# A change to a kernel

A Trainium2 kernel in raw Bass. Each change is traced through the code before it is run; then its result is given, and at the end why.

## The inputs

From the reference program:

~~~python
kernel_name = 'mk_decoder_postln_d2_seqx_r4_a55b09'
~~~

The reference program's inputs, by name, type and shape:

~~~text
x: float32 [4, 1024, 256]
ctx_1024: float32 [4, 77, 256]
L0_attn_rel_pos: float32 [1]
L0_attn_Wq: float32 [256, 256]
L0_attn_Wk: float32 [256, 256]
L0_attn_Wv: float32 [256, 256]
L0_attn_Wo: float32 [256, 256]
L0_xattn_W_out: float32 [256, 256]
L0_xattn_b_out: float32 [256]
L0_ffn_router_w: float32 [256, 64]
L0_ffn_router_b: float32 [64]
L0_ffn_w1: float32 [64, 256, 64]
L0_ffn_b1: float32 [64, 64]
L0_ffn_w2: float32 [64, 64, 256]
L0_ffn_b2: float32 [64, 256]
L0_ffn_sw1: float32 [2, 256, 512]
L0_ffn_sb1: float32 [2, 512]
L0_ffn_sw2: float32 [2, 512, 256]
L0_ffn_sb2: float32 [2, 256]
L1_attn_w_q: float32 [64, 256]
L1_attn_w_k: float32 [64, 256]
L1_attn_w_v: float32 [64, 256]
L1_attn_w_o: float32 [256, 64]
L1_attn_gate: float32 [1]
L1_attn_memory: float32 [64, 64]
L1_attn_memory_norm: float32 [64]
L1_xattn_W_q: float32 [256, 256]
L1_xattn_W_k: float32 [256, 256]
L1_xattn_W_v: float32 [256, 256]
L1_xattn_W_o: float32 [256, 256]
L1_xattn_b_o: float32 [256]
L1_ffn_router_w: float32 [8, 256]
L1_ffn_w_gate: float32 [8, 512, 256]
L1_ffn_w_up: float32 [8, 512, 256]
L1_ffn_w_down: float32 [8, 256, 512]
~~~

## The kernel

This version passes the check below. Parts that the changes do not touch are left out, as marked.

~~~python
from contextlib import ExitStack
import numpy as np
import concourse.bass as bass
from concourse import mybir
F32 = mybir.dt.float32
ALU = mybir.AluOpType
ACT = mybir.ActivationFunctionType
AX = mybir.AxisListType
P = 128
NB, SEQ, DM = 4, 1024, 256
NT = NB * SEQ
KC = DM // P
# ... lines 13 to 18 left out
STEPS = SEQ // P
# ... lines 20 to 22 left out
E1, H1, K1 = 8, 512, 2
# ... lines 24 to 28 left out
UNITS = ES * HS // P
# ... lines 30 to 37 left out
        self.place, turn = {}, {r: 0 for r in rings}
        for job, ring in jobs:
# ... lines 40 to 43 left out
def take(nc, sems, name):
    sems.append(nc.alloc_semaphore(name))
# ... lines 46 to 56 left out
class SharedExperts:
    def __init__(self, nc, ctx, sems):
        def sb(name, shape):
            return ctx.enter_context(nc.sbuf_tensor(f"shared_{name}", shape, F32))
# ... lines 61 to 108 left out
class Rest:
    def __init__(self, nc, ctx, link):
        self.nc, self.link, self.begun = nc, link, False
        self.ones = ctx.enter_context(nc.sbuf_tensor("rest_ones", [P, 2, NB], F32))
    def __call__(self, pool):
        step = Step(pool, self.link)
        if not self.begun:
            self.begun = True
# ... lines 117 to 123 stand in the diff
        for stage, ahead, part in sequence:
            if 0 <= n - ahead < STEPS:
                order.append((stage, n - ahead, part))
    return order
def with_units(order):
    behind = {("wout", STEPS - 1, 1): 2, ("x2t", STEPS - 1, 1): 1, ("rt", STEPS - 1, 0): 2, ("rank", STEPS - 1, 0): 1,
              ("b2", STEPS - 1, 1): 2}
    out, unit = [], 0
    for job in order:
        out.append(job)
        for _ in range(behind.get(job, 0)):
            out.append(("unit", unit, 0))
            unit += 1
    assert unit == UNITS
    return out
def with_late(order):
    behind = [("x0t", 0, 1), ("sig", 0, 0)]
    for i in range(4):
        behind += [("x1t", i, 1), ("q", i, 1), ("mx", i, 1), ("mx", i, 3)]
    behind = behind[:STEPS * K0 + 1 - LATE - 3]
    out, n = [], STEPS * K0 + 1 - len(behind)
    for job in order:
        out.append(job)
        if job in behind:
# ... lines 148 to 153 stand in the diff
    ("wo", 1, 0), ("wo", 1, 1), ("put", 3, 0), ("v", 0, 0), ("v", 0, 1), ("ln1", 1, 0),
    ("wout", 2, 0), ("wout", 2, 1), ("cwt", 3, 0), ("put", 3, 1), ("qk", 0, 0), ("x1t", 1, 0), ("x1t", 1, 1),
    ("mx", 1, 0), ("ln2", 2, 0), ("qk", 0, 1), ("b2", 3, 0), ("b2", 3, 1), ("mx", 1, 1), ("res", 1, 0), ("put", 3, 2),
    ("qk", 0, 2), ("x2t", 2, 0), ("x2t", 2, 1), ("mx", 1, 2), ("put", 3, 3), ("qk", 0, 3), ("mx", 1, 3), ("put", 3, 4),
    ("kt", 0, 0), ("ret", 0, 0), ("kt", 0, 1), ("put", 3, 5), ("mt", 1, 0), ("rt", 2, 0), ("put", 3, 6), ("put", 3, 7),
    ("sc", 1, 0), ("mix", 0, 0), ("top", 2, 0), ("ret", 0, 1), ("pv", 1, 0), ("sc", 1, 1), ("mix", 0, 1), ("up", 0, 0),
    ("rank", 2, 0), ("sc", 1, 2), ("pv", 1, 1), ("sc", 1, 3), ("pv", 1, 2), ("pv", 1, 3),
]
SEQUENCE1 = [
    ("kvt", 1, 0), ("mt", 3, 0), ("wo", 2, 0), ("wo", 2, 1), ("sc", 3, 0), ("ln2", 4, 0), ("num", 1, 0), ("num", 1, 1),
    ("rank", 5, 0), ("sc", 3, 1), ("x2t", 4, 0), ("ln1", 2, 0), ("x2t", 4, 1), ("pv", 3, 0), ("sc", 3, 2), ("pv", 3, 1),
    ("put", 5, 0), ("x1t", 2, 0), ("x1t", 2, 1), ("rt", 4, 0), ("top", 4, 0), ("sc", 3, 3), ("pv", 3, 2), ("q", 2, 0),
    ("pv", 3, 3), ("q", 2, 1), ("x0t", 0, 0), ("x0t", 0, 1), ("mx", 2, 0), ("wout", 3, 0), ("mx", 2, 1), ("lqk", 0, 0),
    ("up", 1, 0), ("sig", 0, 0), ("mx", 2, 2), ("lv", 0, 0), ("ct", 1, 0), ("tri", 0, 0), ("tri", 0, 1), ("mx", 2, 3),
    ("wout", 3, 1),
]
def attention_phase(nc, sems, shared, layer, d, src, src_t, dst, dst_t, experts, prefetch, lists, slots, weights, page_ends,
# ... lines 171 to 177 stand in the diff
    E = experts
    R, K = (R0, K0) if first else (R1, K1)
    TS = NB * P
    with ExitStack() as ctx:
        def sb(name, shape, dt=F32):
            return ctx.enter_context(nc.sbuf_tensor(f"{name}_{layer}", shape, dt))
# ... lines 184 to 186 left out
        psum = {k: ctx.enter_context(nc.psum_tensor(f"bank{k}_{layer}", [P, 512], F32)) for k in range(4)}
        psum["w"] = wide
# ... lines 189 to 196 left out
        wout = sb("wout", [P, KC, DM])
        bout = sb("bout", [P, DM])
        router = sb("router", [P, KC, E])
        half = sb("half", [P, NB])
        eps = sb("eps", [P, NB])
        minus = sb("minus", [P, NB])
# ... lines 203 to 208 left out
        mv = sb("mv", [P, 2, NB, 2])
        rs = sb("rs", [P, 2, 4, NB])
# ... lines 211 to 219 left out
        x2t = sb("x2t", [P, KC, TS])
        lg = sb("lg", [P, NB, E])
        ex = sb("ex", [P, NB, E])
        top8 = sb("top8", [P, NB, 8])
        tsum = sb("tsum", [P, 2, NB])
        nmax = sb("nmax", [P, NB])
        before = sb("before", [P, P])
# ... lines 227 to 232 left out
        late = sb("late", [P, NB, E])
# ... lines 234 to 237 left out
        place = sb("place", [P, NB, E])
        slot = sb("slot", [P, NB, K])
        if first:
# ... lines 241 to 261 left out
            rest = sb("rest", [P, NB, E])
# ... lines 263 to 266 left out
        else:
# ... lines 268 to 280 left out
            sig = sb("sig", [P, 2, 2, P])
# ... lines 282 to 302 left out
        mv_done = [sem("mv1_done"), sem("mv2_done")]
        rstd = [sem("rstd1"), sem("rstd2")]
# ... lines 305 to 320 left out
        else:
            gate_exp = sem("gate_exp")
            sig_done = sem("sig_done")
            comb_done = sem("comb_done")
        def filled(eng, job):
# ... lines 326 to 331 stand in the diff
        def empties(ins, job):
            ins.then_inc(free[plan.place[job][0]], 1)
        def col(t):
            return t.rearrange("(c p) n -> p c n", p=P)
        def blanks(i):
# ... lines 337 to 343 left out
        others = [(causal[:], d["causal"]), (wout[:], col(d["wout"])), (bout[:], d["bout"]), (router[:], col(d["router"])),
                  (before[:], d["before"]), (ones_sq[:], d["ones_sq"])]
        context = (ctx_t, d["ctx_t"].rearrange("b (c p) n -> p b c n", p=P))
        if first:
# ... lines 348 to 352 left out
            loads += [(wo[:], col(d["wo"])),
                      (router_b[:], d["router_b"].broadcast_to([P, E])), (b2[:], d["b2"]),
# ... lines 355 to 373 left out
        def _(sp):
# ... lines 375 to 399 left out
            for n in range(STEPS + 3 if first else 0):
                for k, at in clearing(n):
                    sp.dma_start(lists[at * CLEAR * R0:(at + 1) * CLEAR * R0, :].rearrange("(p t) n -> p t n", p=P),
                                 zero[:].unsqueeze(1).broadcast_to([P, CLEAR * R0 // P, DM])).then_inc(blank[k], 16)
# ... lines 404 to 414 left out
                if 0 <= n - 2 < STEPS:
                    emptied(sp, ("x2t", n - 2, 0))
                    emptied(sp, ("x2t", n - 2, 1))
                    for b in range(NB):
                        at = b * SEQ + (n - 2) * P
                        sp.dma_start(dst_t[:, at:at + P].rearrange("(c p) n -> p c n", p=P),
                                     x2t[:, :, b * P:(b + 1) * P]).then_inc(sent_cols, 16)
# ... lines 422 to 436 left out
                if 0 <= n - 2 < STEPS:
# ... lines 438 to 440 left out
                    sp.dma_start(route[n - 2, 0], place[:].rearrange("p b e -> p (b e)")).then_inc(sent_place, 16)
# ... lines 442 to 457 left out
            if first:
                sp.wait_ge(sent_cols, 64 * STEPS)
                sp.wait_ge(sent_place, 16 * STEPS)
                sp.wait_ge(sent_cw, 16 * STEPS)
# ... lines 462 to 475 stand in the diff
            begin_here(pool)
            nc.gpsimd.memset(half[:], -0.5)
            nc.gpsimd.memset(minus[:], -1.0)
            nc.gpsimd.memset(eps[:], LN_EPS).then_inc(pool_ready, 1)
# ... lines 480 to 484 left out
            if first:
                for n in range(ES):
                    nc.gpsimd.tensor_tensor(b2[:], b2[:], sb2[0:E, n], ALU.add).then_inc(pool_ready, 1)
                    pool.wait_ge(pool_ready, POOL_READY - 1 + n)
            for stage, i, part_no in order:
                if stage == "late":
                    late_on_pool(pool, i)
                if stage == "ln1":
                    norm_scale(0, i)
                if stage == "ln1" and not first:
                    pool.wait_ge(x1_done, NB * (i + 1))
                    if i >= ahead:
                        emptied(pool, ("wout", i - ahead, 1))
# ... lines 498 to 504 stand in the diff
                        pool.wait_ge(blank[i], 16 * len(blanks(i)))
                    elif part_no > 2 or i >= STEPS - 2:
                        shared.rest(pool)
                    b, at = part_no // 2, 4 * (part_no % 2)
                    for k in range(at, at + 4):
                        pool.indirect_dma_start(
                            out=lists, out_offset=bass.IndirectOffsetOnAxis(ap=slots[:, b, i, k:k + 1], axis=0),
                            in_=z2[i % 3][:, b, :], in_offset=None).then_inc(scattered[i % 3], 16)
# ... lines 513 to 519 stand in the diff
                                out=lists, out_offset=bass.IndirectOffsetOnAxis(ap=slots[:, b, i, k:k + 1], axis=0),
                                in_=x2[:, i % 2, b, :], in_offset=None).then_inc(scattered[i % 2], 16)
            if first:
                pool.wait_ge(blank[STEPS - 1], 16 * len(blanks(STEPS - 1)))
        @block.scalar
        def _(act):
# ... lines 526 to 533 left out
            for job in order:
                stage, i, p = job
                pair = slice(2 * p, 2 * p + 2)
                if stage == "unit":
# ... lines 538 to 544 left out
                if stage in ("x0t", "x1t", "x2t"):
                    out = {"x0t": xt, "x1t": x1t, "x2t": x2t}[stage]
                    ps = filled(act, job)
                    if stage == "x2t" and first and i:
# ... lines 549 to 565 left out
                if stage == "q":
                    move(qt[:, p], filled(act, job)[:], job)
                if stage == "mt":
                    move(peak_t[:], filled(act, job)[:], job)
                if stage == "sc":
                    ps = filled(act, job)
                    empties(nc.scalar.activation(pt[0:CTX, p % 2].rearrange("k (j n) -> k j n", j=4), ps[0:CTX],
                                                 ACT.Exp, scale=score_scale), job)
                if stage == "rt":
                    act.wait_ge(lg_done, i + 1)
                    nc.scalar.activation(ex[:], lg[:], ACT.Exp).then_inc(ex_done, 1)
                if stage == "cwt":
                    ps = filled(act, job)
                    move(cwt[:], ps[0:E], job)
                if stage == "ln1":
                    act.wait_ge(rstd[0], i + 1)
                    for b in range(NB):
# ... lines 583 to 593 stand in the diff
        @block.vector
        def _(dve):
            step = Step(dve, shared.dve_step)
            made = [0]
            def make(ins):
# ... lines 599 to 601 left out
            def norm_sums(which, job, z, residual):
                stage, i, p = job
                if first or stage == "wout":
                    of = slice(2 * p, 2 * p + 2)
                    numbers = (2 * p, 2 * p + 1)
                else:
                    of = slice(p, NB, 2)
                    numbers = (p, p + 2)
                ps = filled(dve, job)
                empties(nc.vector.tensor_tensor(z[:, of], ps[:].rearrange("p (b n) -> p b n", b=2), residual[:, of],
                                                ALU.add), job)
                emptied(dve, job)
                nc.vector.bn_stats(stats[:, which, numbers[0]], z[:, numbers[0]])
                step(nc.vector.bn_stats(stats[:, which, numbers[1]], z[:, numbers[1]]))
                nc.vector.bn_aggr(mv[:, which, numbers[0]], stats[:, which, numbers[0]])
                nc.vector.bn_aggr(mv[:, which, numbers[1]], stats[:, which, numbers[1]]).then_inc(mv_done[which], 1)
# ... lines 618 to 672 left out
            for job in order:
# ... lines 674 to 678 left out
                if stage == "res":
                    dve.wait_ge(x1_done, NB * (i + 1))
                    nc.vector.tensor_tensor(x1b[:, i % ahead], x[:, i % 2], bout[:].unsqueeze(1).broadcast_to([P, NB, DM]),
                                            ALU.add).then_inc(x1b_done, 1)
# ... lines 683 to 758 left out
                if stage == "pv":
# ... lines 760 to 765 left out
                    for h in range(2):
                        ins = nc.vector.tensor_tensor(
                            ratio[:].rearrange("p (c t h e) -> p h c t e", c=KC, t=4, h=2)[:, h],
                            turned[:].rearrange("p (c h t e) -> p h c t e", c=KC, h=2, t=4)[:, h, :, :, 0:XD],
                            rden[:].rearrange("p (c h t) -> p h c t", c=KC, h=2)[:, h].unsqueeze(3)
                            .broadcast_to([P, KC, 4, XD]), ALU.mult)
# ... lines 772 to 774 left out
                if stage == "rt":
                    ps = filled(dve, job)
                    logits = ps[:, 0:NB * E].rearrange("p (b e) -> p b e", b=NB)
                    if first:
                        empties(nc.vector.tensor_tensor(lg[:], logits, router_b[:].unsqueeze(1)
                                                        .broadcast_to([P, NB, E]), ALU.add), job)
# ... lines 781 to 783 left out
                    step(nc.vector.tensor_reduce(nmax[:], lg[:], AX.X, ALU.max))
                    nc.vector.tensor_tensor(lg[:], lg[:], nmax[:].unsqueeze(2).broadcast_to([P, NB, E]),
                                            ALU.subtract).then_inc(lg_done, 1)
                if stage == "top":
                    dve.wait_ge(ex_done, i + 1)
# ... lines 789 to 797 stand in the diff
                    step(nc.vector.tensor_scalar(chosen[:], rest[:], 0.0, None, ALU.is_lt))
                    step(nc.vector.tensor_tensor(rest[:], chosen[:], ex[:], ALU.mult))
                    if i:
                        dve.wait_ge(sent_cw, 16 * i)
                    nc.vector.tensor_tensor(cw[:], rest[:], tsum[:, 1].unsqueeze(2).broadcast_to([P, NB, E]),
                                            ALU.mult).then_inc(cw_done, 1)
                    for b in range(NB):
                        ins = nc.vector.tensor_tensor(counts[:, b + 1], counts[:, b], chosen[:, b], ALU.add)
# ... lines 806 to 808 left out
                if stage == "top" and not first:
                    for b in range(NB):
                        ins = nc.vector.max_index(top_u[:, b], top8[:, b], ex[:, b])
                    step(ins)
                    step(nc.vector.tensor_copy(top_i[:].rearrange("p (b k) -> p b k", b=NB), top_u[:, :, 0:K1]))
# ... lines 814 to 827 stand in the diff
                    ends = page_ends[:, i]
                    step(nc.vector.tensor_scalar(pages_i[:, 0], ps[:, NB * E:(NB + 2) * E]
                                                 .rearrange("p (a e) -> p a e", a=2), float(R - 1), None, ALU.add))
                    step(nc.vector.tensor_scalar(pages_i[:, 1], pages_i[:, 0], R.bit_length() - 1, None,
                                                 ALU.logical_shift_right))
                    step(nc.vector.tensor_copy(pages[:], pages_i[:, 1]))
                    nc.vector.tensor_scalar(book[:, 3], pages[:, 0], float(R), None, ALU.mult)
                    step(nc.vector.tensor_tensor(book[:, 0], pages[:, 1], pages[:, 0], ALU.subtract))
                    step(nc.vector.tensor_tensor_scan(ends, ones_row[:], book[:, 0],
                                                      page_ends[:, i - 1, E - 1:E] if i else 0.0, ALU.mult, ALU.add))
                    step(nc.vector.tensor_tensor(book[:, 1], ends, book[:, 0], ALU.subtract))
                    step(nc.vector.tensor_tensor(book[:, 1], book[:, 1], pages[:, 0], ALU.subtract))
                    step(nc.vector.scalar_tensor_tensor(out=book[:, 2], in0=book[:, 1], scalar=float(R),
                                                        in1=base[:], op0=ALU.mult, op1=ALU.subtract))
                    if first and i:
                        dve.wait_ge(sent_place, 16 * i)
                    nc.vector.tensor_tensor(place[:], ranks, base[:].unsqueeze(1).broadcast_to([P, NB, E]), ALU.add)
                    empties(nc.vector.tensor_tensor(late[:], ranks, book[:, 3].unsqueeze(1)
                                                    .broadcast_to([P, NB, E]), ALU.is_ge), job)
                    emptied(dve, job)
                    step(nc.vector.scalar_tensor_tensor(out=book[:, 1], in0=book[:, 0], scalar=0.0,
                                                        in1=book[:, 2], op0=ALU.is_gt, op1=ALU.mult))
                    step(nc.vector.tensor_tensor(base[:], base[:], book[:, 1], ALU.add))
# ... lines 851 to 858 left out
                    else:
                        step(nc.vector.tensor_tensor(placed[:], hot[:],
                                                     place[:].unsqueeze(2).broadcast_to([P, NB, K1, E]), ALU.mult))
                        step(nc.vector.tensor_reduce(slot[:], placed[:], AX.X, ALU.add))
# ... lines 863 to 866 left out
                if stage == "b2":
# ... lines 868 to 870 left out
                    pair = slice(2 * p, 2 * p + 2)
                    empties(nc.vector.tensor_tensor(x2s[:, pair], ps[:].rearrange("p (b n) -> p b n", b=2),
                                                    z2[i % 3][:, pair], ALU.add), job)
        @block.tensor
        def _(pe):
            mm, tr = nc.tensor.matmul, nc.tensor.transpose
            def take_bank(job):
                k, use = plan.place[job]
                if use:
                    pe.wait_ge(free[k], use)
                return psum[k]
            def fills(ins, job):
                ins.then_inc(full[plan.place[job][0]], 1)
            def quarter(r):
# ... lines 885 to 890 stand in the diff
            else:
                pe.wait_ge(consts, CONSTS)
                for b in range(NB):
                    out = take_bank(("key", b, 0))
                    for g in range(KC):
                        for c in range(KC):
                            mm(out[:, g * CTX:(g + 1) * CTX], wk[:, c, g * P:(g + 1) * P], ctx_t[:, b, c],
                               start=c == 0, stop=c == KC - 1)
                    for c in range(KC):
                        ins = mm(out[0:CTX, DM:2 * DM], ctx_t[:, b, c], wv[:, c], start=c == 0, stop=c == KC - 1)
                    fills(ins, ("key", b, 0))
# ... lines 902 to 905 left out
            for job in order:
# ... lines 907 to 909 left out
                if first and job == ("mx", 0, 0):
                    pe.wait_ge(ready, READY)
                if stage == "unit":
                    if i == 0:
                        emptied(pe, ("sc", STEPS - 1, NB - 1))
# ... lines 915 to 920 stand in the diff
                    if p:
                        continue
                    outs = [take_bank((stage, i, h)) for h in range(2)]
                else:
                    out = take_bank(job)
                if stage == "qk":
                    pe.wait_ge(xt_in[i % 2], 64 * (i // 2 + 1))
                    for c in range(KC):
                        ins = mm(out[:], wqk[:, c, p * P:(p + 1) * P], xt[:, i % 2, c], start=c == 0, stop=c == KC - 1)
                    fills(ins, job)
                if stage == "v":
                    pe.wait_ge(xt_in[i % 2], 64 * (i // 2 + 1))
                    for bb in range(2):
                        for c in range(KC):
                            ins = mm(out[:, bb * DM:(bb + 1) * DM], xt[:, i % 2, c, toks(2 * p + bb)], wv[:, c],
                                     start=c == 0, stop=c == KC - 1)
                    fills(ins, job)
                if stage == "kt":
                    for a in range(2, 4):
                        emptied(pe, ("qk", i, a))
                    for bb in range(2):
                        for c in range(KC):
                            ins = tr(out[:, (bb * KC + c) * P:(bb * KC + c + 1) * P], qk[:, 2 + c, toks(2 * p + bb)],
# ... lines 944 to 955 left out
                if stage == "mix":
# ... lines 957 to 959 left out
                    for bb in range(2):
                        b = 2 * p + bb
                        for g in range(2):
# ... lines 963 to 966 left out
                            for r in range(4):
                                h = 4 * g + r
                                of = (r * 4 + bb * 2 + g) * P
# ... lines 970 to 991 left out
                if stage in ("x0t", "x1t", "x2t"):
# ... lines 993 to 996 left out
                    for bb in range(2):
                        b = 2 * p + bb
                        of = x[:, i % 2, b] if stage != "x2t" else z2[i % 3][:, b] if first else x2[:, i % 2, b]
# ... lines 1000 to 1089 left out
                if stage == "sc":
                    emptied(pe, ("mt", i, 0))
                    for n in range(4):
                        c, h = n // 2, n % 2
                        for r in range(4):
                            mm(out[0:CTX, r, n * P:(n + 1) * P], keys[quarter(r), p, c, h * CTX:(h + 1) * CTX],
                               qt[quarter(r), c, toks(p)], start=True, stop=False, skip_group_check=True)
                        for r in range(4):
                            ins = mm(out[0:CTX, r, n * P:(n + 1) * P], sel[quarter(r), n], peak_t[quarter(r), toks(p)],
                                     start=False, stop=True, skip_group_check=True)
                    fills(ins, job)
                if stage == "pv":
                    emptied(pe, ("sc", i, p))
                    for c in range(KC):
                        for h in range(2):
                            at = (c * 2 + h) * P
                            for r in range(4):
                                of = (r * 4 + c * 2 + h) * P
                                ins = mm(out[quarter(r), at:at + P], vals[:, p, c * 8 + 2 * r + h],
                                         pt[0:CTX, p % 2, of:of + P], start=True, stop=True)
                    fills(ins, job)
                if stage == "wout":
                    pe.wait_ge(att_done, NB * i + 2 * p + 2)
                    for bb in range(2):
                        for c in range(KC):
                            ins = mm(out[:, bb * DM:(bb + 1) * DM], att_t[:, c, toks(2 * p + bb)], wout[:, c],
                                     start=c == 0, stop=c == KC - 1)
# ... lines 1117 to 1128 stand in the diff
                    ins = mm(out[:, 0:NB * E], ones_sq[:], counts[:, 0:NB].rearrange("p b e -> p (b e)"), start=False,
                             stop=True)
                    ins = mm(out[:, NB * E:(NB + 2) * E].rearrange("p (a e) -> p a e", a=2), ones_sq[:],
                             counts[:, 0::NB], start=True, stop=True)
                    fills(ins, job)
                if stage == "cwt":
                    pe.wait_ge(cw_done, i + 1)
                    for b in range(NB):
                        ins = tr(out[0:E, toks(b)], cw[:, b], ident[:])
                    fills(ins, job)
                if stage == "b2":
                    emptied(pe, ("cwt", i, 0))
                    for bb in range(2):
                        ins = mm(out[:, bb * DM:(bb + 1) * DM], cwt[:, toks(2 * p + bb)], b2[:], start=True, stop=True)
                    fills(ins, job)
# ... lines 1144 to 1149 left out
        return ([(sent_rows[k], 16 * len(range(k, STEPS, 2))) for k in range(2)] + [(slot_done, STEPS)],
                [(scattered[k], 16 * NB * K1 * len(range(k, STEPS, 2))) for k in range(2)])
# ... lines 1152 to 1156 left out
def feed_order():
    begun = -(-PAGES_OF_STEP[0] // 4)
    order, unit, eighth, weigh, to_send = [], [UNITS], [0], [0], []
# ... lines 1160 to 1176 left out
    def weights(n):
# ... lines 1178 to 1202 left out
def feed_phase(nc, sems, shared_sems, d, w1, w_in, lists, page_ends, results, slots, weights, last_x2, last_slots, src, src_t, dst,
# ... lines 1204 to 1207 left out
    order = feed_order()
    with ExitStack() as ctx:
        def sb(name, shape, dt=F32):
            return ctx.enter_context(nc.sbuf_tensor(f"e_{name}", shape, dt))
        def sem(name):
            return take(nc, sems, f"e_{name}")
        def bank(name):
            return ctx.enter_context(nc.psum_tensor(f"e_{name}", [P, 512], F32))
# ... lines 1216 to 1240 left out
        half, eps, stats, mv = sums_memory
        consts2 = sem("consts2")
        w2_in = sem("w2_in")
        put = sem("put")
        plan = sem("plan")
# ... lines 1246 to 1259 left out
        stats_done, mv_done, ve_done, rstd = sem("stats_done"), sem("mv_done"), sem("ve_done"), sem("rstd")
# ... lines 1261 to 1275 left out
        def scale(pool, s):
            pool.wait_ge(mv_done, s + 1)
            nc.gpsimd.tensor_tensor(mv[:, s % 2, :, 2], mv[:, s % 2, :, 1], eps[:], ALU.add).then_inc(ve_done, 1)
            pool.wait_ge(ve_done, s + 1)
            nc.gpsimd.tensor_tensor(mv[:, s % 2, :, 3], mv[:, s % 2, :, 2], half[:], ALU.pow).then_inc(rstd, 1)
# ... lines 1281 to 1288 left out
        def gather(pool, c):
# ... lines 1290 to 1299 left out
            if c:
                shared_sems.rest(pool)
# ... lines 1302 to 1308 left out
        def add_up(dve, n):
# ... lines 1310 to 1322 left out
            if k == K0 - 1:
                dve.wait_ge(summed, n + 1)
                if s:
                    dve.wait_ge(mv_done, s)
# ... lines 1327 to 1334 left out
                ins.then_inc(mv_done, 1)
        def norm(dve, n):
            dve.wait_ge(rstd, n + 1)
# ... lines 1338 to 1356 left out
        def _(sp):
# ... lines 1358 to 1381 left out
            shared = 2
            for kind, n in order:
                if kind == "quad":
                    if n == 0:
                        for of_before, count in put_before:
                            sp.wait_ge(of_before, count)
                        sp.wait_ge(put, 16 * NB * K0)
# ... lines 1389 to 1413 left out
        def _(pool):
            of_last, count = placed
            pool.wait_ge(of_last, count)
            for b in range(NB):
                for k in range(K0):
                    if k % 4 == 0:
                        shared_sems.rest(pool)
                    pool.indirect_dma_start(
                        out=lists, out_offset=bass.IndirectOffsetOnAxis(ap=last_slots[:, b, k:k + 1], axis=0),
                        in_=last_x2[:, b, :], in_offset=None).then_inc(put, 16)
            begin_here(pool)
            nc.gpsimd.memset(half[:], -0.5)
            nc.gpsimd.memset(eps[:], LN_EPS).then_inc(ready, 1)
# ... lines 1427 to 1462 left out
        def _(dve):
            step = [0]
            def work(ins):
                step[0] += 1
                ins.then_inc(plan, 1)
                dve.wait_ge(plan, step[0])
# ... lines 1469 to 1496 left out
            def begin():
# ... lines 1498 to 1501 left out
                nc.vector.tensor_copy(w2[:].rearrange("p (g q) n -> p q g n", q=2)[:, :, :, DM], b1[:]).then_inc(plan, 1)
                dve.wait_ge(plan, PLANNED + 1)
                dve.wait_ge(w_in, 16)
                stage(0)
            for kind, n in order:
# ... lines 1507 to 1511 left out
                if kind == "weigh":
                    s, part = n // 6, n % 3
                    pair = slice(n % 6 // 3 * 2, n % 6 // 3 * 2 + 2)
                    place, cw = (routed[:, a].rearrange("p (b e) -> p b e", b=NB)[:, pair] for a in range(2))
                    if n:
                        dve.wait_ge(weighed, n)
                    else:
                        dve.wait_ge(put, 16 * NB * K0)
# ... lines 1520 to 1543 left out
        def _(pe):
            mm, tr = nc.tensor.matmul, nc.tensor.transpose
# ... lines 1546 to 1576 left out
            for kind, n in order:
                if kind == "unit":
# ... lines 1579 to 1583 left out
                    if n == PLAN_BEHIND:
                        begin_here(pe)
                        pe.wait_ge(consts2, 16 * len(loads2))
                        pe.wait_ge(plan, PLANNED - 1)
# ... lines 1588 to 1590 left out
                if kind == "quad":
                    if n == 0:
                        pe.wait_ge(plan, PLANNED)
# ... lines 1594 to 1605 left out
def gated_order():
    at = {}
    def put(T, item):
# ... lines 1609 to 1624 left out
    order = []
# ... lines 1626 to 1628 left out
def gated_phase(nc, sems, shared, d, wg, wu, w_in, lists, page_ends, results, slots, weights, src, dst, block, over,
# ... lines 1630 to 1634 left out
    order = gated_order()
    with ExitStack() as ctx:
        def sb(name, shape, dt=F32):
            return ctx.enter_context(nc.sbuf_tensor(f"d_{name}", shape, dt))
        def sem(name):
            return take(nc, sems, f"d_{name}")
        def bank(name):
            return ctx.enter_context(nc.psum_tensor(f"d_{name}", [P, 512], F32))
# ... lines 1643 to 1660 left out
        mv = sb("mv", [P, 4, 4])
        half = sb("half", [P, 1])
        eps = sb("eps", [P, 1])
        wd = sb("wd", [P, E1 * HC, DM])
        consts, wd_in = sem("consts"), sem("wd_in")
        plan = sem("plan")
# ... lines 1667 to 1675 left out
        summed, mv_done, ve_done, rstd = sem("summed"), sem("mv_done"), sem("ve_done"), sem("rstd")
# ... lines 1677 to 1728 left out
        def _(pool):
            begin_here(pool)
            nc.gpsimd.memset(half[:], -0.5)
            nc.gpsimd.memset(eps[:], LN_EPS).then_inc(shared.ready, 1)
            pool.wait_ge(shared.ready, 2)
# ... lines 1734 to 1744 left out
            def scale(u):
                pool.wait_ge(mv_done, u + 1)
                nc.gpsimd.tensor_tensor(mv[:, u % 4, 2:3], mv[:, u % 4, 1:2], eps[:], ALU.add).then_inc(ve_done, 1)
                pool.wait_ge(ve_done, u + 1)
                nc.gpsimd.tensor_tensor(mv[:, u % 4, 3:4], mv[:, u % 4, 2:3], half[:], ALU.pow).then_inc(rstd, 1)
# ... lines 1750 to 1772 left out
        def _(dve):
            step = [0]
            links = Step(dve, shared.dve_step)
            def work(ins):
                step[0] += 1
                ins.then_inc(plan, 1)
                dve.wait_ge(plan, step[0])
# ... lines 1780 to 1787 left out
            dve.wait_ge(shared.turned, 2)
# ... lines 1789 to 1803 left out
            for kind, n in order:
                if kind == "tile":
# ... lines 1806 to 1811 left out
                    nc.vector.tensor_tensor(h[:, n % 2], gate[:, n % 2], up[n % 2][:], ALU.mult).then_inc(h_done, 1)
# ... lines 1813 to 1816 left out
                if kind == "sum":
# ... lines 1818 to 1821 left out
                    dve.wait_ge(got[n % NG], 16 * K1 * (n // NG + 1))
# ... lines 1823 to 1825 left out
                    nc.vector.scalar_tensor_tensor(out=sum_of, in0=picked[:, n % NG, 1], scalar=weights[:, b, s, 1:2],
                                                   in1=sum_of, op0=ALU.mult, op1=ALU.add).then_inc(summed, 1)
# ... lines 1828 to 1831 left out
                    nc.vector.bn_aggr(mv[:, n % 4, 0:2], stats[:, n % 2]).then_inc(mv_done, 1)
                if kind == "norm":
                    s, b = n // NB, n % NB
                    dve.wait_ge(rstd, n + 1)
                    nc.vector.tensor_scalar(acc[:, s % NA, b], acc[:, s % NA, b], mv[:, n % 4, 0:1], mv[:, n % 4, 3:4],
                                            ALU.subtract, ALU.mult).then_inc(out_done, 1)
        @block.tensor
        def _(pe):
            mm, tr = nc.tensor.matmul, nc.tensor.transpose
# ... lines 1841 to 1874 left out
            pe.wait_ge(plan, PLANNED - 1)
            tr(hp[0:1, 0:P], of_page[:], ident[:]).then_inc(shared.turned, 1)
            rows_in(0)
            pe.wait_ge(plan, PLANNED)
# ... lines 1879 to 1885 left out
def decoder(nc, a, out):
# ... lines 1887 to 1895 left out
    layer0.update(wq=a["L0_wq"], wk=a["L0_wk"], wv=a["L0_wv"], wo=a["L0_wo"], wout=a["L0_wout"], bout=a["L0_bout"],
                  router=a["L0_router"], router_b=a["L0_router_b"], b2=a["L0_b2"], sb2=a["L0_sb2"],
                  sw1=a["L0_sw1"], sw2=a["L0_sw2"], sb1=a["L0_sb1"])
    layer1 = {k: a[k] for k in ("ident", "head_mask", "ctx_t", "causal", "iota", "before", "ones_sq")}
    layer1.update(wq1=a["L1_mq"], wk1=a["L1_mk"], wv1=a["L1_mv"], wo1=a["L1_mo"], gate=a["L1_gate"],
                  memory=a["L1_memory"], mem_norm=a["L1_norm"], mem_norm_rows=a["L1_norm_rows"],
                  wq=a["L1_wq"], wk=a["L1_wk"], wv=a["L1_wv"], wout=a["L1_wout"], bout=a["L1_bout"],
                  router=a["L1_router"])
    with ExitStack() as ctx:
# ... lines 1905 to 1919 left out
        sums_memory = [ctx.enter_context(nc.sbuf_tensor(f"sums_{name}", shape, F32)) for name, shape in (
            ("half", [P, NB]), ("eps", [P, NB]), ("stats", [P, NB, 6]), ("mv", [P, 2, NB, 4]))]
        shared = Shared(nc, sems)
        shared.rest = Rest(nc, ctx, shared.pool_step)
        experts = SharedExperts(nc, ctx, sems)
        with nc.Block() as block:
            over, put_before, placed = attention_phase(
                nc, sems, shared, 0, layer0, a["x"], a["x_t"], res1, res1_t, E0, load_layer0, lists0, slots0, weights0, page_ends0,
                halves[1], route0, block, units=experts)
            last_x2 = halves[1][:, 6144:7168].rearrange("p (b n) -> p b n", b=NB)
            over, kept, late_on_pool, late_on_vector = feed_phase(
                nc, sems, shared, dict(w2=a["L0_w2"], b1=a["L0_b1"], ident=a["ident"], tile_no=a["dest"]), as_cols[0], w_in, lists0, page_ends0, results0,
                       slots0, weights0, last_x2, slots0[:, :, STEPS - 1], res1, res1_t, mid, halves[1], route0,
                       block, over, put_before, placed, sums_memory, experts)
            over, put_before = attention_phase(
                nc, sems, shared, 1, layer1, mid.rearrange("(b s) n -> b s n", b=NB), None, res2, None, E1, load_layer1,
                        lists0, slots1, weights1, page_ends1, block=block, over=over, kept=kept,
                            late_on_pool=late_on_pool, late_on_vector=late_on_vector, units=experts)
            gated_phase(nc, sems, shared, dict(wd=a["L1_wd"], ident=a["ident"], tile_no=a["dest"]), as_cols[0], as_cols[1], w_in,
# ... lines 1939 to 1999 left out
~~~

## The check

Each version is built for the chip and then run in the instruction-level simulator with its race detector on. The run must end, and the outputs must be finite and agree with the reference within bounds. A version can fail by a data race, a semaphore race, a deadlock, NaN or inf, wrong values, a read of memory that it has not written, or a refusal by the build. The simulator fills memory that was never written with NaN and refuses most reads of bytes that still belong to an earlier tile.

## Change 1, to the kernel above

~~~diff
--- before.py
+++ after.py
@@ -117,7 +117,7 @@
             step(self.nc.gpsimd.memset(self.ones[:], 1.0))
         step(self.nc.gpsimd.tensor_tensor(self.ones[:, 1], self.ones[:, 0], self.ones[:, 0], ALU.pow))
 WIDE = ("ret", "mx", "sc")
-MARKS = ("ln1", "ln2", "res", "top", "put", "sig", "late", "unit")
+MARKS = ("ln1", "ln2", "res", "top", "put", "sig", "late", "unit", "rt2")
 def steady(sequence):
     order = []
     for n in range(STEPS + max(ahead for _, ahead, _ in sequence)):
@@ -148,6 +148,14 @@
             out.append(("late", n, 0))
             n += 1
     return out
+def with_end(order):
+    n = STEPS - 1
+    start = order.index(("rt", n - 1, 0))
+    end = [("rt", n - 1, 0), ("sc", n, 3), ("wout", n, 0), ("top", n - 1, 0), ("pv", n, 2), ("pv", n, 3), ("ln2", n, 0),
+           ("wout", n, 1), ("x2t", n, 0), ("rank", n - 1, 0), ("ln2", n, 1), ("rt", n, 0), ("x2t", n, 1), ("rt2", n, 0),
+           ("put", n - 1, 0), ("top", n, 0), ("rank", n, 0), ("put", n, 0)]
+    assert sorted(order[start:] + [("ln2", n, 1), ("rt2", n, 0)]) == sorted(end), order[start:]
+    return order[:start] + end
 def bank_jobs(order):
     return [(job, "wide" if job[0] in WIDE else "narrow") for job in order if job[0] not in MARKS]
 SEQUENCE0 = [
@@ -171,7 +179,7 @@
                     spare=None, route=None, block=None,
                     over=(), kept=(), late_on_pool=None, late_on_vector=None, units=None):
     first = layer == 0
-    order = with_units(steady(SEQUENCE0)) if first else with_late(steady(SEQUENCE1))
+    order = with_units(steady(SEQUENCE0)) if first else with_end(with_late(steady(SEQUENCE1)))
     prep_jobs = [] if first else [(("key", b, 0), "narrow") for b in range(NB)]
     plan = Banks(prep_jobs + bank_jobs(order), {"wide": ["w"], "narrow": [0, 1, 2, 3]}, shared.uses)
     score_scale = 1.0 if first else float(XD) ** -0.5
@@ -326,6 +334,8 @@
             k, use = plan.place[job]
             eng.wait_ge(full[k], use + 1)
             return psum[k]
+        def halved(i):
+            return not first and i == STEPS - 1
         def emptied(eng, job):
             k, use = plan.place[job]
             eng.wait_ge(free[k], use + 1)
@@ -462,14 +472,14 @@
         @block.gpsimd
         def _(pool):
             step = Step(pool, shared.pool_step)
-            def norm_scale(which, i):
-                var, mean = mv[:, which, :, 1], mv[:, which, :, 0]
-                pool.wait_ge(mv_done[which], 2 * (i + 1))
-                step(nc.gpsimd.tensor_tensor(rs[:, which, 0], var, eps[:], ALU.add))
-                nc.gpsimd.tensor_tensor(rs[:, which, 2], mean, minus[:], ALU.mult)
-                step(nc.gpsimd.tensor_tensor(rs[:, which, 1], rs[:, which, 0], half[:], ALU.pow))
-                nc.gpsimd.tensor_tensor(rs[:, which, 3], rs[:, which, 2], rs[:, which, 1], ALU.mult)\
-                    .then_inc(rstd[which], 1)
+            def norm_scale(which, i, of=slice(0, NB), pairs=2):
+                var, mean = mv[:, which, of, 1], mv[:, which, of, 0]
+                ve, rstds, less, shift = (rs[:, which, k, of] for k in range(4))
+                pool.wait_ge(mv_done[which], 2 * i + pairs)
+                step(nc.gpsimd.tensor_tensor(ve, var, eps[:, of], ALU.add))
+                nc.gpsimd.tensor_tensor(less, mean, minus[:, of], ALU.mult)
+                step(nc.gpsimd.tensor_tensor(rstds, ve, half[:, of], ALU.pow))
+                nc.gpsimd.tensor_tensor(shift, less, rstds, ALU.mult).then_inc(rstd[which], 1)
             if not first:
                 for n in range(LATE, LATE + 3):
                     late_on_pool(pool, n)
@@ -498,7 +508,10 @@
                     nc.gpsimd.tensor_tensor(x1b[:, i % ahead], x[:, i % 2], bout[:].unsqueeze(1).broadcast_to([P, NB, DM]), ALU.add)\
                         .then_inc(x1b_done, 1)
                 if stage == "ln2":
-                    norm_scale(1, i)
+                    if halved(i):
+                        norm_scale(1, i, slice(2 * part_no, 2 * part_no + 2), part_no + 1)
+                    else:
+                        norm_scale(1, i)
                 if stage == "put" and first and i < STEPS - 1:
                     if part_no == 0:
                         pool.wait_ge(slot_done, i + 1)
@@ -513,7 +526,9 @@
                 if stage == "put" and not first:
                     pool.wait_ge(slot_done, i + 1)
                     for b in range(NB):
-                        if b == 2:
+                        if b == 2 and halved(i):
+                            shared.rest(pool)
+                        elif b == 2:
                             pool.wait_ge(scattered[i % 2], 16 * (NB * K1 * (i // 2) + b * K1))
                         for k in range(K1):
                             pool.indirect_dma_start(
@@ -583,11 +598,11 @@
                         nc.scalar.activation(x[:, i % 2, b], x[:, i % 2, b], ACT.Identity, bias=rs[:, 0, 3, b:b + 1],
                                              scale=rs[:, 0, 1, b:b + 1]).then_inc(x1_done, 1)
                 if stage == "ln2":
-                    act.wait_ge(rstd[1], i + 1)
+                    act.wait_ge(rstd[1], i + 1 + p)
                     if not first and i >= 2:
                         act.wait_ge(scattered[i % 2], 16 * NB * K1 * (i // 2))
                         act.wait_ge(sent_rows[i % 2], 16 * (i // 2))
-                    for b in range(NB):
+                    for b in range(2 * p, 2 * p + 2) if halved(i) else range(NB):
                         nc.scalar.activation(z2[i % 3][:, b] if first else x2[:, i % 2, b], z2[i % len(z2)][:, b], ACT.Identity,
                                              bias=rs[:, 1, 3, b:b + 1], scale=rs[:, 1, 1, b:b + 1])\
                             .then_inc(x2_done, 1)
@@ -789,9 +804,9 @@
                     for b in range(NB):
                         ins = nc.vector.max(top8[:, b], ex[:, b])
                     step(ins)
-                    step(nc.vector.tensor_reduce(tsum[:, 0], top8[:, :, 0:8 if first else K1], AX.X, ALU.add))
+                if stage == "top" and first:
+                    step(nc.vector.tensor_reduce(tsum[:, 0], top8[:, :, 0:8], AX.X, ALU.add))
                     step(nc.vector.reciprocal(tsum[:, 1], tsum[:, 0]))
-                if stage == "top" and first:
                     for b in range(NB):
                         ins = nc.vector.match_replace(rest[:, b], top8[:, b], ex[:, b], -1.0)
                     step(ins)
@@ -814,14 +829,16 @@
                     step(nc.vector.tensor_tensor(hot[:].rearrange("p b k e -> p (b k) e"),
                                                  iota[:].unsqueeze(1).broadcast_to([P, NB * K1, E]),
                                                  top_i[:].unsqueeze(2).broadcast_to([P, NB * K1, E]), ALU.is_equal))
-                    nc.vector.tensor_tensor(weights[:, :, i, :], top8[:, :, 0:K1],
-                                            tsum[:, 1].unsqueeze(2).broadcast_to([P, NB, K1]), ALU.mult)
                     step(nc.vector.tensor_tensor(chosen[:], hot[:, :, 0], hot[:, :, 1], ALU.add))
                     for b in range(NB):
                         ins = nc.vector.tensor_tensor(counts[:, b + 1], counts[:, b], chosen[:, b], ALU.add)
                         if b < NB - 1:
                             step(ins)
                     ins.then_inc(mask_done, 1)
+                    step(nc.vector.tensor_reduce(tsum[:, 0], top8[:, :, 0:K1], AX.X, ALU.add))
+                    step(nc.vector.reciprocal(tsum[:, 1], tsum[:, 0]))
+                    nc.vector.tensor_tensor(weights[:, :, i, :], top8[:, :, 0:K1],
+                                            tsum[:, 1].unsqueeze(2).broadcast_to([P, NB, K1]), ALU.mult)
                 if stage == "rank":
                     ps = filled(dve, job)
                     ranks = ps[:, 0:NB * E].rearrange("p (b e) -> p b e", b=NB)
@@ -885,6 +902,13 @@
                 return slice(32 * r, 32 * (r + 1))
             def toks(b):
                 return slice(b * P, (b + 1) * P)
+            def route_rows(out, i, rows, last):
+                for b in rows:
+                    for c in range(KC):
+                        ins = mm(out[:, b * E:(b + 1) * E], x2t[:, c, toks(b)], router[:, c], start=c == 0,
+                                 stop=c == KC - 1)
+                if last:
+                    fills(ins, ("rt", i, 0))
             begin_here(pe)
             if first:
                 pe.wait_ge(consts_soon, 16 * len(soon))
@@ -915,6 +939,9 @@
                     units.inward(nc, pe, i, wide[:, 0])
                     if i:
                         units.outward(nc, pe, i - 1, [wide[:, 1], wide[:, 2]])
+                if stage == "rt2":
+                    emptied(pe, ("x2t", i, 1))
+                    route_rows(psum[plan.place[("rt", i, 0)][0]], i, range(2, NB), True)
                 if stage in MARKS:
                     continue
                 if stage in ("tri", "num") or (stage == "wo" and not first):
@@ -1117,12 +1144,9 @@
                     fills(ins, job)
                 if stage == "rt":
                     emptied(pe, ("x2t", i, 0))
-                    emptied(pe, ("x2t", i, 1))
-                    for b in range(NB):
-                        for c in range(KC):
-                            ins = mm(out[:, b * E:(b + 1) * E], x2t[:, c, toks(b)], router[:, c], start=c == 0,
-                                     stop=c == KC - 1)
-                    fills(ins, job)
+                    if not halved(i):
+                        emptied(pe, ("x2t", i, 1))
+                    route_rows(out, i, range(2 if halved(i) else NB), not halved(i))
                 if stage == "rank":
                     pe.wait_ge(mask_done, i + 1)
                     mm(out[:, 0:NB * E], before[:], chosen[:].rearrange("p b e -> p (b e)"), start=True, stop=False)
~~~

### Trace

1. The hunks, in order.
 - `MARKS` gains `"rt2"`, so `bank_jobs` gives it no bank.
 - `with_end` is new. It rewrites the tail of layer 1's job list, splits `ln2` of the last step in two and adds `rt2`.
 - `order` for layer 1 becomes `with_end(with_late(steady(SEQUENCE1)))`. The GpSimd, ScalarE, VectorE and TensorE loops and the bank plan use it.
 - `halved(i)` is true for layer 1, i = 7.
 - `norm_scale` takes a column slice `of` and a count `pairs`. It touches `mv`, `rs`, `eps`, `minus`, `half`, `mv_done`, `rstd`.
 - GpSimd `ln2` calls it per half when halved.
 - GpSimd `put`, halved: `shared.rest(pool)` replaces the wait on `scattered` at b == 2.
 - ScalarE `ln2` waits for `i + 1 + p` and runs two of the four rows when halved.
 - VectorE `top`: the `tsum` sums move. For layer 1 they follow `mask_done`.
 - TensorE: `route_rows` is added, `rt2` finishes rows 2 and 3, and `rt` does rows 0 and 1 only when halved.

2. Does the assert in `with_end` hold? STEPS = 1024 / 128 = 8, so n = 7. In `steady`, `("rt", 4, 0)` gives rt 6 at trip 10. After it in that trip come top 6, sc (7,3), pv (7,2), pv (7,3), wout (7,0), wout (7,1). Trip 11 gives rank 6, ln2 7, x2t (7,0), x2t (7,1), put 6, rt 7, top 7. Trip 12 gives rank 7 and put 7. That is 16 jobs, and 18 with the two additions. `end` lists the same 18. The late jobs stand behind steps 0 to 3 only, so none falls in the tail, and the assert is satisfied.

3. Do the halves of the norm match their semaphores? `norm_sums` at stage `wout` uses `of = slice(2 * p, 2 * p + 2)` and raises `mv_done` once per p. Part 0 waits for 2*7+1 = 15 and part 1 for 16. `rstd[1]` then reaches 8 and 9, and ScalarE waits `i + 1 + p` = 8 and 9. In layer 0 every `ln2` has p = 0, so its wait is still i + 1. The counts agree.

4. Could GpSimd overwrite `rs` of step 6 while ScalarE still reads it, now that it starts at 15? The 15th `mv_done` comes from VectorE's wout (7,0), which stands behind VectorE's rt 6. That needs `filled(dve, job)` for rt 6, which TensorE fills only after `emptied(pe, ("x2t", i, 0))` and `("x2t", i, 1)` at i = 6. ScalarE evicts those after its own ln2 6 in its FIFO. The chain orders the write. Part 1 writes columns 2 and 3, apart from those part 0's readers use.

5. `top`: in layer 1 the reduce over `top8[:, :, 0:K1]` and the reciprocal now run after `mask_done`, each through `step`, and then `weights` is written from `tsum[:, 1]`. `top8` was stepped earlier by `step(ins)`. In layer 0 the reduce uses 0:8 and stays in front of `match_replace`. Every value still has its writer before its reader.

6. `put`, i = 7: the dropped wait at b == 2 asked for 16*(8*3 + 4) = 448 on `scattered[1]`. It protected no buffer that is rewritten in this loop. Total completion is still returned in the list of `scattered` counts, and `rest` writes only its own `ones` tensor. The spacing of the DMAs changes, and nothing printed reads early because of it.

7. The split `rt` on TensorE: `out = take_bank(job)` at rt 7, rows 0 and 1 in columns 0 to 2E. Then `rt2` writes rows 2 and 3 into the same bank through `plan.place`, and `fills` fires once. In the Trainium skill's account of PSUM, `first_mm` clears written-bits and leaves data alone. The first rows are complete, so a later `start` there costs nothing. The x2t (7,1) bank is a different one, because rt's bank has not been released.

8. Does the tail run to its end on each queue? From `end`, by engine:
 - TensorE: ..., x2t (7,0), rank 6, rt 7 (rows 0 and 1), x2t (7,1), rt2, rank 7.
 - ScalarE: ..., ln2 (7,0), x2t (7,0), ln2 (7,1), rt 7, x2t (7,1).
 - VectorE: ..., wout (7,1), rank 6, rt 7, top 7, rank 7.

 TensorE's wait for x2t (7,0) on `x2_done` lies in left-out lines. If it asks only for its own two rows it is met by ln2 (7,0); the step goes on under that better case.

9. ScalarE at rt 7 executes `act.wait_ge(lg_done, i + 1)`, that is 8. Who gives the eighth `lg_done`? VectorE, at the end of its rt 7, which begins with `ps = filled(dve, job)`. Who fills that bank? `route_rows(out, i, range(2 ...), not halved(i))` passes last = False, so the first part does not call `fills`. Only `rt2` does, with `True`.

10. `rt2` first runs `emptied(pe, ("x2t", i, 1))`. The release of x2t (7,1) belongs to ScalarE: `if stage in ("x0t", "x1t", "x2t"):` then `ps = filled(act, job)`, with no test of p printed. In ScalarE's list this job stands behind `("rt", n, 0)`. ScalarE is strict FIFO and its own instruction stream waits at `lg_done` first, so the eviction is not reached.

11. Does any line loosen that ring? The rt branch on ScalarE is unchanged and has no `halved` test. `"rt2"` has no branch on ScalarE that would move the Exp to a later point. VectorE cannot pass `filled` early, as `full` of that bank has one increment per use. Formerly x2t (7,1) stood in front of rt 7, so the eviction preceded the wait. Now the ring is ScalarE rt 7 → VectorE rt 7 → TensorE rt2 → ScalarE x2t (7,1), on one engine in the wrong order. The unprinted lines of ScalarE's x2t branch cannot alter it unless they hand the second half to another engine, which the printed `filled(act, job)` speaks against.

12. Weighing: order counts, `rs` reuse, bank sharing and `top` all close. The ring in steps 9 to 11 needs no particular timing. It is met on every schedule in the last step of layer 1, and nothing before it raises another fault. The run is forecast to stop with ScalarE, VectorE and TensorE waiting on each other.

Verdict before the run: it deadlocks (chance of passing: 5 in 100).

### Result

The version deadlocked.

~~~text
DeadlockException: Deadlock detected!
simulate(): machine quiescent with 35 timeline(s) still parked — deadlock:
  core 0 I-21366: parked on SemWait { wait: SyncWait { sync_type: semaphore, id: 213, ant_name: Some("slot_done_1"), wait_mode: sem_ge_imm, wait_value: Some(8), wait_reg: None }, receive_overhead_ns: 8 }
  core 0 I-21812: parked on SemWait { wait: SyncWait { sync_type: semaphore, id: 208, ant_name: Some("lg_done_1"), wait_mode: sem_ge_imm, wait_value: Some(8), wait_reg: None }, receive_overhead_ns: 8 }
  core 0 I-23486: parked on SemWait { wait: SyncWait { sync_type: semaphore, id: 103, ant_name: Some("full1"), wait_mode: sem_ge_imm, wait_value: Some(115), wait_reg: None }, receive_overhead_ns: 7 }
[cut]
~~~

## Trying a fix

Steps 9 to 11 found this ring. ScalarE's Exp parks on `lg_done_1` at 8; the wait on `full1` for 115 is likely VectorE's `rt` 7, and `slot_done_1` at 8 is GpSimd's `put`. The Exp must move behind `x2t` (7,1); `rt2` keeps TensorE's split.

~~~diff
--- before.py
+++ after.py
@@ -587,5 +587,5 @@
                     empties(nc.scalar.activation(pt[0:CTX, p % 2].rearrange("k (j n) -> k j n", j=4), ps[0:CTX],
                                                  ACT.Exp, scale=score_scale), job)
-                if stage == "rt":
+                if stage == ("rt2" if halved(i) else "rt"):
                     act.wait_ge(lg_done, i + 1)
                     nc.scalar.activation(ex[:], lg[:], ACT.Exp).then_inc(ex_done, 1)
~~~

ScalarE now evicts `x2t` (7,1) before it waits for `lg_done`, so `rt2` can fill the bank and VectorE can give the eighth count. `end` holds one `rt2`, so there is still one Exp per step. Reaching `lg_done` also shows that `x2t` (7,0) was passed. What remains is a fault hidden behind the stop: the dropped `scattered` wait, the shared bank, or a left-out count in the last `put`. None is visible in the printed lines. Chance of passing: 86 in 100.

The patched version passed the check.

The run confirms that the ring is gone and that no other fault shows in the simulator; the patched version was not run on a chip. The patch cures the fault and adds no order beyond need: the Exp takes all four rows, so it could never start before `rt2`. Both halves of `ln2` and the split on TensorE stay.

## Why change 1 failed

The deciding rule comes from the code: in this tail the order of the job list is the program order of each engine that loops over it. Before the change both evictions of x2t stood in front of `rt` on ScalarE, and TensorE filled the bank inside `rt`, so the wait for `lg_done` never held back what it needed. A chip was not run, but the same semaphore waits form the same ring there, so the kernel would hang.

The trace in hindsight. The forecast was right, and steps 9 to 11 decided it. Step 7 is false in its reason: "The x2t (7,1) bank is a different one, because rt's bank has not been released". `plan.place` fixes every bank when the kernel is built, and a bank not yet released makes `take_bank` wait instead of choosing another; the lines of `Banks` that deal the banks are left out, so the trace could not show that the two differ. Step 2 lists rank 6 in front of ln2 7, while `SEQUENCE1` gives them the other way round; the assert sorts both lists, so its conclusion stands. Step 8 assumed an `x2_done` wait in left-out lines; ScalarE reached its wait for `lg_done`, which stands behind x2t (7,0), so ln2 (7,0) did meet that wait. Step 11 inferred from the printed `filled(act, job)` that ScalarE evicts the second half. The pass of the patched version also settles the doubts on `rs` reuse, the dropped `scattered` wait and the shared bank, for the simulator.

To carry over. When one job of a list that several engines share is split in two and its list is reordered, check for each engine at which half it waits, and whether a job that the second half needs stands behind that wait on the same engine.
